# A change to a kernel

A Trainium2 kernel in Tile for eight cores. Each change is traced through the code before it is run; then its result is given, and at the end why.

## The inputs

From the reference program:

~~~python
kernel_name = 'mk_decoder_preln_d1_seqx_r4_385c3f'
~~~

The reference program's inputs, by name, type and shape, before any split over the cores:

~~~text
x: bfloat16 [8, 256, 512]
ctx_2048: bfloat16 [8, 256, 512]
L0_attn_Wq: bfloat16 [512, 512]
L0_attn_bq: bfloat16 [512]
L0_attn_Wk: bfloat16 [512, 512]
L0_attn_bk: bfloat16 [512]
L0_attn_Wv: bfloat16 [512, 512]
L0_attn_bv: bfloat16 [512]
L0_attn_Wo: bfloat16 [512, 512]
L0_attn_bo: bfloat16 [512]
L0_xattn_ssm_kernel: bfloat16 [32, 512]
L0_xattn_D: bfloat16 [32]
L0_ffn_w_router: bfloat16 [8, 512]
L0_ffn_w1: bfloat16 [8, 352, 512]
L0_ffn_w2: bfloat16 [8, 512, 352]
L0_ffn_w3: bfloat16 [8, 352, 512]
~~~

## The kernel

This version passes the check below.

~~~python
import math
import ml_dtypes
import numpy as np
import concourse.bass as bass
from concourse import mybir
BF = mybir.dt.bfloat16
F32 = mybir.dt.float32
ALU = mybir.AluOpType
ACT = mybir.ActivationFunctionType
AX = mybir.AxisListType
H, D, E = 16, 32, 512
NX, FE = 8, 352
OFF = [0, 8, 15, 21, 26, 30, 33, 35, 36]
def input_shard_spec():
    batch = (("core_a", "core_b", "hbm"), None, None)
    return {"x": batch, "ctx_2048": batch}
def _slopes():
    start = 2 ** (-(2 ** -(math.log2(H) - 3)))
    return [start * start**i for i in range(H)]
def _aug_rows():
    bf = ml_dtypes.bfloat16
    a = np.zeros((128, 4, 2, 128), np.float32)
    sl = np.asarray(_slopes(), np.float32)
    for g in range(4):
        for c in range(4):
            a[32 * g + c, c] = 1.0
            a[32 * g + 4 + c, c] = 1.0
            rest = (sl[4 * c + g] * np.arange(256, dtype=np.float32)).reshape(2, 128)
            for r in range(3):
                term = rest.astype(bf).astype(np.float32)
                a[32 * g + 8 + r, c] = term
                rest = rest - term
    return a.astype(bf)
def kernel(tc, ins, outs):
    nc = tc.nc
    out = outs[0]
    slopes = _slopes()
    from contextlib import ExitStack
    with ExitStack() as es:
        cst = es.enter_context(tc.tile_pool(name="cst", bufs=1))
        wts = es.enter_context(tc.tile_pool(name="wts", bufs=1))
        big = es.enter_context(tc.tile_pool(name="big", bufs=1))
        wk = es.enter_context(tc.tile_pool(name="wk", bufs=2))
        sm = es.enter_context(tc.tile_pool(name="sm", bufs=4))
        dr = es.enter_context(tc.tile_pool(name="dr", bufs=1, space=bass.MemoryType.DRAM))
        pp = es.enter_context(tc.tile_pool(name="pp", bufs=6, space=bass.MemoryType.PSUM))
        pa = es.enter_context(tc.tile_pool(name="pa", bufs=1, space=bass.MemoryType.PSUM))
        def ps(shape=(128, 512), dt=F32):
            return pp.tile(list(shape), dt, tag="ps", name="ps")
        xin = big.tile([128, 2, E], BF, name="xin", tag="xin")
        nc.sync.dma_start(out=xin[:], in_=ins["x"][0].rearrange("(t p) e -> p t e", p=128))
        xp = big.tile([128, 2, E], BF, name="xp")
        for t in range(2):
            nc.sync.dma_start(out=xp[:, t, :],
                              in_=ins["x"][0, t * 128 : (t + 1) * 128].rearrange("(h j) e -> j h e", j=8))
        kern = big.tile([32, 640], BF, name="kern")
        dcol = big.tile([32, 1], BF, name="dcol")
        nc.scalar.dma_start(out=kern[:, 128:640], in_=ins["L0_xattn_ssm_kernel"][:, :])
        nc.scalar.dma_start(out=dcol[:], in_=ins["L0_xattn_D"][:].rearrange("(h o) -> h o", o=1))
        nc.vector.memset(kern[:, 0:128], 0.0)
        nc.vector.tensor_add(kern[:, 128:129], kern[:, 128:129], dcol[:])
        kscr = dr.tile([32, 640], BF, name="kscr")
        nc.scalar.dma_start(out=kscr[:, :], in_=kern[:])
        aug_d = nc.inline_tensor(_aug_rows(), name="aug_rows")
        aug = cst.tile([128, 4, 2, 128], BF, name="aug")
        nc.scalar.dma_start(out=aug[:], in_=aug_d[:, :, :, :])
        bqk = cst.tile([128, 2, 4], BF, name="bqk")
        with nc.allow_non_contiguous_dma(reason="small bias columns"):
            nc.scalar.dma_start(out=bqk[:, 0, :], in_=ins["L0_attn_bq"][:].rearrange("(c p) -> p c", p=128))
            nc.scalar.dma_start(out=bqk[:, 1, :], in_=ins["L0_attn_bk"][:].rearrange("(c p) -> p c", p=128))
        bvb = cst.tile([128, E], BF, name="bvb")
        bob = cst.tile([128, E], BF, name="bob")
        nc.scalar.dma_start(out=bvb[:], in_=ins["L0_attn_bv"][:].partition_broadcast(128))
        nc.scalar.dma_start(out=bob[:], in_=ins["L0_attn_bo"][:].partition_broadcast(128))
        wrt = cst.tile([128, 4, NX], BF, name="wrt")
        with nc.allow_non_contiguous_dma(reason="small router"):
            for c in range(4):
                nc.scalar.dma_start(
                    out=wrt[:, c, :],
                    in_=ins["L0_ffn_w_router"][:, c * 128 : (c + 1) * 128].rearrange("e p -> p e"),
                )
        wqkvo = []
        for n in ("Wq", "Wk", "Wv"):
            w = wts.tile([128, 4, E], BF, name=n)
            nc.sync.dma_start_transpose(out=w[:], in_=ins["L0_attn_" + n][:, :])
            wqkvo.append(w)
        wq, wkk, wv = wqkvo
        ctxT = big.tile([128, 4, 256], BF, name="ctxT")
        nc.sync.dma_start_transpose(out=ctxT[:], in_=ins["ctx_2048"][0])
        wo = wts.tile([128, 4, E], BF, name="wo")
        nc.sync.dma_start_transpose(out=wo[:], in_=ins["L0_attn_Wo"][:, :])
        toep = big.tile([128, 32, 512], BF, name="toep", tag="toep")
        for h0 in range(0, 32, 4):
            src = kscr[h0 : h0 + 4, 1:513]
            src = bass.AP(tensor=src.tensor, offset=src.offset, ap=[[1, 128], [640, 4], [1, 512]])
            nc.gpsimd.dma_start(out=toep[:, h0 : h0 + 4, :], in_=src)
        ident = cst.tile([128, 128], BF, name="ident")
        nc.gpsimd.memset(ident[:], 1.0)
        nc.gpsimd.affine_select(out=ident[:], in_=ident[:], pattern=[[-1, 128]], compare_op=ALU.is_equal,
                                fill=0.0, base=0, channel_multiplier=1)
        flip = cst.tile([128, 128], BF, name="flip")
        nc.gpsimd.memset(flip[:], 1.0)
        nc.gpsimd.affine_select(out=flip[:], in_=flip[:], pattern=[[1, 128]], compare_op=ALU.is_equal,
                                fill=0.0, base=-127, channel_multiplier=1)
        cmask = cst.tile([128, 1, 128], BF, name="cmask")
        nc.gpsimd.memset(cmask[:], 0.0)
        nc.gpsimd.affine_select(out=cmask[:, 0, :], in_=cmask[:, 0, :], pattern=[[1, 128]], compare_op=ALU.is_ge,
                                fill=-1e30, base=0, channel_multiplier=-1)
        mhalf = cst.tile([128, 1], F32, name="mhalf")
        nc.gpsimd.memset(mhalf[:], -0.5)
        dist = cst.tile([128, 384], F32, name="dist")
        nc.gpsimd.iota(dist[:, 0:128], pattern=[[1, 128]], base=0, channel_multiplier=0,
                       allow_small_or_imprecise_dtypes=True)
        nc.gpsimd.iota(dist[:, 128:384], pattern=[[1, 256]], base=0, channel_multiplier=0,
                       allow_small_or_imprecise_dtypes=True)
        nc.gpsimd.affine_select(out=dist[:, 0:128], in_=dist[:, 0:128], pattern=[[-1, 128]], compare_op=ALU.is_ge,
                                fill=-1e30, base=0, channel_multiplier=1)
        nc.gpsimd.affine_select(out=dist[:, 128:384], in_=dist[:, 128:384], pattern=[[-1, 256]], compare_op=ALU.is_ge,
                                fill=-1e30, base=128, channel_multiplier=1)
        bias = cst.tile([128, H, 384], F32, name="bias")
        for h in range(H):
            nc.vector.tensor_scalar(bias[:, h, :], dist[:], float(slopes[h]), None, ALU.mult)
        def layernorm(src, dst):
            st = sm.tile([128, 6], F32, name="st", tag="st")
            mv = sm.tile([128, 2], F32, name="mv", tag="mv")
            ve = sm.tile([128, 1], F32, name="ve", tag="ve")
            rs = sm.tile([128, 1], F32, name="rs", tag="rs")
            nc.vector.bn_stats(st[:], src)
            nc.vector.bn_aggr(mv[:], st[:])
            nc.vector.tensor_scalar(ve[:], mv[:, 1:2], 1e-5, None, ALU.add)
            nc.gpsimd.tensor_tensor(rs[:], ve[:], mhalf[:], ALU.pow)
            nc.vector.tensor_scalar(dst, src, mv[:, 0:1], rs[:], ALU.subtract, ALU.mult)
        kT2 = big.tile([128, 4, 8, 32], BF, name="kT2", tag="kT2")
        for l2 in range(2):
            p = ps((128, 2, 32, 8))
            nc.tensor.matmul(p[:], lhsT=flip[:], rhs=ctxT[:, 2 * l2 : 2 * l2 + 2, :], start=True, stop=True)
            nc.scalar.copy(kT2[:, 2 * l2 : 2 * l2 + 2].rearrange("p l i h -> p l h i"), p[:])
        kv = big.tile([128, 4, 36, 32], BF, name="kv")
        for i in range(8):
            n = 8 - i
            nc.vector.tensor_tensor(
                kv[:, :, OFF[i] : OFF[i + 1], :],
                kT2[:, :, i:8, :],
                kT2[:, :, i : i + 1, :].to_broadcast([128, 4, n, 32]),
                ALU.mult,
            )
        y = big.tile([128, 4, 36, 32], BF, name="y")
        def conv_group(h0, nh, k):
            p = ps((128, 3, 4, 36))
            for hh in range(nh):
                h = h0 + hh
                for d in range(4):
                    nc.tensor.matmul(
                        p[:, hh, d:4, :],
                        lhsT=toep[:, h, d * 128 : (d + 1) * 128],
                        rhs=kv[:, 0 : 4 - d, :, h],
                        start=(d == 0),
                        stop=(d == 3),
                        skip_group_check=True,
                    )
            dst = y[:].rearrange("p l r h -> p h l r")[:, h0 : h0 + nh].rearrange("p h l r -> p h l r")
            if k % 2:
                nc.scalar.copy(dst, p[:, 0:nh])
            else:
                nc.vector.tensor_copy(dst, p[:, 0:nh])
        xb = big.tile([128, 2, E], F32, name="xb", tag="xb")
        xnT = big.tile([128, 4, 256], BF, name="xnT", tag="xnT")
        for t in range(2):
            xn = wk.tile([128, E], BF, name="xn", tag="lnout")
            layernorm(xin[:, t, :], xn[:])
            p = ps((128, 4, 128), BF)
            for c in range(4):
                nc.tensor.transpose(p[:, c, :], xn[:, c * 128 : (c + 1) * 128], ident[:])
            nc.scalar.copy(xnT[:, :, t * 128 : (t + 1) * 128], p[:])
        for t in range(2):
            nc.gpsimd.tensor_tensor(xb[:, t, :], xp[:, t, :], bob[:], ALU.add)
        qT = big.tile([128, 4, 256], BF, name="qT")
        kT = big.tile([128, 4, 256], BF, name="kT")
        bqkf = cst.tile([128, 2, 4], F32, name="bqkf")
        nc.vector.tensor_copy(bqkf[:], bqk[:])
        scale = 1.0 / math.sqrt(D)
        for w, dst, bi in ((wq, qT, 0), (wkk, kT, 1)):
            for c2 in range(2):
                p = ps((128, 2, 256))
                for cc in range(2):
                    c = 2 * c2 + cc
                    for k in range(4):
                        nc.tensor.matmul(p[:, cc, :], lhsT=w[:, k, c * 128 : (c + 1) * 128], rhs=xnT[:, k, :],
                                         start=(k == 0), stop=(k == 3), skip_group_check=True)
                for cc in range(2):
                    c = 2 * c2 + cc
                    nc.vector.tensor_scalar(dst[:, c, :], p[:, cc, :], bqkf[:, bi, c : c + 1],
                                            scale if bi == 0 else 1.0, ALU.add, ALU.mult)
        va = big.tile([128, 2, H, 33], BF, name="va")
        nc.gpsimd.memset(va[:, :, :, 32:33], 1.0)
        for t in range(2):
            p = ps()
            for k in range(4):
                nc.tensor.matmul(p[:], lhsT=xnT[:, k, t * 128 : (t + 1) * 128], rhs=wv[:, k, :],
                                 start=(k == 0), stop=(k == 3))
            nc.vector.tensor_tensor(va[:, t, :, 0:32], p[:].rearrange("p (h d) -> p h d", d=32),
                                    bvb[:].rearrange("p (h d) -> p h d", d=32), ALU.add)
        mneg = big.tile([128, 2, 4, 4], F32, name="mneg")
        mm = big.tile([128, 2, 4, 32], BF, name="mm")
        nc.gpsimd.memset(mm[:], 0.0)
        nc.gpsimd.memset(mm[:, :, :, 8:11], 1.0)
        mT = big.tile([128, 256], BF, name="mT")
        PT = big.tile([128, 3, 4, 4, 128], BF, name="PT")
        x1 = big.tile([128, 2, E], F32, name="x1")
        def attn_tile(t):
            nk = 128 * (t + 1)
            cs = 4 // (t + 1)
            for c0 in range(0, 4, cs):
                tiles = []
                for g in range(4):
                    p = ps((128, cs, nk))
                    tiles.append(p)
                for cc in range(cs):
                    for g in range(4):
                        r = slice(32 * g, 32 * g + 32)
                        nc.tensor.matmul(tiles[g][:, cc, :], lhsT=qT[r, c0 + cc, t * 128 : t * 128 + 128],
                                         rhs=kT[r, c0 + cc, 0:nk], start=True, stop=True, skip_group_check=True)
                for g in range(4):
                    for cc in range(cs):
                        c = c0 + cc
                        h = 4 * c + g
                        junk = wk.tile([128, 256], BF, name="junk")
                        nc.vector.tensor_tensor_reduce(
                            out=junk[:, 0:nk], in0=tiles[g][:, cc, :],
                            in1=bias[:, h, 0:128] if t == 0 else bias[:, h, 128:384],
                            scale=-1.0, scalar=3.0e38, op0=ALU.add, op1=ALU.min,
                            accum_out=mneg[:, t, g, c : c + 1])
            nc.vector.tensor_copy(mm[:, t, :, 0:4], mneg[:, t])
            nc.vector.tensor_tensor(mm[:, t, :, 4:8], mneg[:, t], mm[:, t, :, 0:4], ALU.subtract)
            p = ps((128, 128), BF)
            nc.tensor.transpose(p[:], mm[:, t].rearrange("p g r -> p (g r)"), ident[:])
            nc.vector.tensor_copy(mT[:, t * 128 : (t + 1) * 128], p[:])
            for kt in range(t + 1):
                slot = t + kt
                tiles = [ps((128, 4, 128)) for _ in range(4)]
                if kt == t:
                    for g in range(4):
                        nc.tensor.matmul(tiles[g][:], lhsT=ident[:], rhs=cmask[:].to_broadcast([128, 4, 128]),
                                         start=True, stop=False, skip_group_check=True)
                for c in range(4):
                    for g in range(4):
                        r = slice(32 * g, 32 * g + 32)
                        qs = slice(t * 128, t * 128 + 128)
                        nc.tensor.matmul(tiles[g][:, c, :], lhsT=kT[r, c, kt * 128 : kt * 128 + 128],
                                         rhs=qT[r, c, qs], start=(kt != t), stop=False, skip_group_check=True)
                        nc.tensor.matmul(tiles[g][:, c, :], lhsT=aug[r, c, kt, :],
                                         rhs=mT[r, qs], start=False, stop=True, skip_group_check=True)
                for g in range(4):
                    nc.scalar.activation(PT[:, slot, g], tiles[g][:], ACT.Exp)
            o = wk.tile([128, E], BF, name="o")
            for hb in range(2):
                p = ps((128, 8, 33))
                for hh in range(8):
                    h = 8 * hb + hh
                    c, g = h // 4, h % 4
                    for kt in range(t + 1):
                        nc.tensor.matmul(p[:, hh, :], lhsT=PT[:, t + kt, g, c, :], rhs=va[:, kt, h, :],
                                         start=(kt == 0), stop=(kt == t), skip_group_check=True)
                rc = sm.tile([128, 8, 1], F32, name="rc", tag="rc")
                nc.vector.reciprocal(rc[:], p[:, :, 32:33])
                nc.vector.tensor_tensor(o[:, hb * 256 : (hb + 1) * 256].rearrange("p (h d) -> p h d", d=32),
                                        p[:, :, 0:32], rc[:].to_broadcast([128, 8, 32]), ALU.mult)
            pT = ps((128, 4, 128), BF)
            for c in range(4):
                nc.tensor.transpose(pT[:, c, :], o[:, c * 128 : (c + 1) * 128], ident[:])
            oT = wk.tile([128, 4, 128], BF, name="oT")
            nc.scalar.copy(oT[:].rearrange("p c (j h) -> p c h j", j=8), pT[:].rearrange("p c (h j) -> p c h j", j=8))
            p = ps()
            for c in range(4):
                nc.tensor.matmul(p[:], lhsT=oT[:, c, :], rhs=wo[:, c, :], start=(c == 0), stop=(c == 3))
            nc.vector.tensor_tensor(x1[:, t, :], p[:], xb[:, t, :], ALU.add)
        attn_tile(0)
        attn_tile(1)
        k = 0
        for h0 in range(0, 32, 3):
            conv_group(h0, min(3, 32 - h0), k)
            k += 1
        w1T, w3T, w2T = [], [], []
        NW = 2 * 4 * FE + 3 * E
        wtail = big.tile([128, 3, NW], BF, name="wtail", tag="toep")
        for e in range(NX):
            if e < 5:
                wfull = wts.tile([128, NW], BF, name=f"wx{e}")[:]
            else:
                wfull = wtail[:, e - 5, :]
            t1 = wfull[:, 0 : 4 * FE].rearrange("p (k f) -> p k f", f=FE)
            t3 = wfull[:, 4 * FE : 8 * FE].rearrange("p (k f) -> p k f", f=FE)
            t2 = wfull[:, 8 * FE :].rearrange("p (k f) -> p k f", f=E)
            nc.sync.dma_start_transpose(out=t1[:], in_=ins["L0_ffn_w1"][e])
            nc.sync.dma_start_transpose(out=t3[:], in_=ins["L0_ffn_w3"][e])
            for j, f0 in enumerate((0, 128, 224)):
                nc.sync.dma_start_transpose(out=t2[:, j : j + 1, :], in_=ins["L0_ffn_w2"][e][:, f0 : f0 + 128])
            nc.gpsimd.memset(t2[0:32, 2, :], 0.0)
            w1T.append(t1)
            w3T.append(t3)
            w2T.append(t2)
        x2 = big.tile([128, 2, E], F32, name="x2", tag="xb")
        xn3T = big.tile([128, 4, 256], BF, name="xn3T", tag="xnT")
        cwB = big.tile([128, NX, 256], BF, name="cwB", tag="kT2")
        def xattn_tile(t):
            hs = slice(16 * t, 16 * t + 16)
            qn = wk.tile([128, E], BF, name="qn", tag="lnout")
            layernorm(x1[:, t, :], qn[:])
            p = ps((128, 4, 128), BF)
            for c in range(4):
                nc.tensor.transpose(p[:, c, :], qn[:, c * 128 : (c + 1) * 128], ident[:])
            q2 = wk.tile([128, 4, 8, 16], BF, name="q2")
            nc.scalar.copy(q2[:].rearrange("p l i h -> p l (i h)"), p[:])
            P = wk.tile([128, 4, 8, 8, 16], BF, name="P", bufs=1)
            for i in range(8):
                n = 8 - i
                nc.vector.tensor_tensor(P[:, :, i, i:8, :], y[:, :, OFF[i] : OFF[i + 1], hs],
                                        q2[:, :, i : i + 1, :].to_broadcast([128, 4, n, 16]), ALU.mult)
                if i < 7:
                    nc.vector.tensor_tensor(P[:, :, i + 1 : 8, i, :], y[:, :, OFF[i] + 1 : OFF[i + 1], hs],
                                            q2[:, :, i + 1 : 8, :], ALU.mult)
            pacc = ps()
            for l in range(4):
                for r in range(8):
                    nc.tensor.matmul(pacc[:, l * 128 : (l + 1) * 128], lhsT=P[:, l, r].rearrange("p j h -> p (j h)"),
                                     rhs=ident[:], start=(r == 0), stop=(r == 7), skip_group_check=True)
            nc.vector.tensor_tensor(x2[:, t, :], pacc[:], x1[:, t, :], ALU.add)
            xn3 = wk.tile([128, E], BF, name="xn3", tag="lnout")
            layernorm(x2[:, t, :], xn3[:])
            p = ps((128, 4, 128), BF)
            for c in range(4):
                nc.tensor.transpose(p[:, c, :], xn3[:, c * 128 : (c + 1) * 128], ident[:])
            ts_ = slice(t * 128, t * 128 + 128)
            nc.scalar.copy(xn3T[:, :, ts_], p[:])
            pl = ps((128, NX))
            for c in range(4):
                nc.tensor.matmul(pl[:], lhsT=xn3T[:, c, ts_], rhs=wrt[:, c, :], start=(c == 0), stop=(c == 3))
            lg = sm.tile([128, NX], F32, name="lg", tag="lg")
            nc.vector.tensor_copy(lg[:], pl[:])
            m8 = sm.tile([128, 8], F32, name="m8", tag="m8")
            nc.vector.max(m8[:], lg[:])
            nm = sm.tile([128, 1], F32, name="nm", tag="nm")
            nc.vector.tensor_scalar(nm[:], m8[:, 0:1], -1.0, None, ALU.mult)
            ex = sm.tile([128, NX], F32, name="ex", tag="ex")
            nc.scalar.activation(ex[:], lg[:], ACT.Exp, bias=nm[:])
            mk = sm.tile([128, NX], F32, name="mk", tag="mk")
            nc.vector.tensor_scalar(mk[:], lg[:], m8[:, 1:2], None, ALU.is_ge)
            nc.vector.tensor_mul(ex[:], ex[:], mk[:])
            sw = sm.tile([128, 1], F32, name="sw", tag="sw")
            nc.vector.reduce_sum(sw[:], ex[:], axis=AX.X)
            nc.vector.reciprocal(sw[:], sw[:])
            cw = sm.tile([128, NX], BF, name="cw", tag="cw")
            nc.vector.tensor_scalar(cw[:], ex[:], sw[:], None, ALU.mult)
            for e4 in range(2):
                p = ps((128, 4, 128))
                for ee in range(4):
                    e = 4 * e4 + ee
                    nc.tensor.matmul(p[:, ee, :], lhsT=cw[:, e : e + 1].to_broadcast([128, 128]), rhs=ident[:],
                                     start=True, stop=True, skip_group_check=True)
                nc.scalar.copy(cwB[:, 4 * e4 : 4 * e4 + 4, ts_], p[:])
        xattn_tile(0)
        xattn_tile(1)
        acc = [pa.tile([128, E], F32, name=f"acc{t}") for t in range(2)]
        for e in range(NX):
            gw = wk.tile([128, 3, 256], BF, name="gw", bufs=3)
            for j, f0 in enumerate((0, 128, 224)):
                p = ps((128, 2, 256))
                for k in range(4):
                    nc.tensor.matmul(p[:, 0, :], lhsT=w1T[e][:, k, f0 : f0 + 128], rhs=xn3T[:, k, :],
                                     start=(k == 0), stop=(k == 3), skip_group_check=True)
                for k in range(4):
                    nc.tensor.matmul(p[:, 1, :], lhsT=w3T[e][:, k, f0 : f0 + 128], rhs=xn3T[:, k, :],
                                     start=(k == 0), stop=(k == 3), skip_group_check=True)
                s = wk.tile([128, 256], BF, name="s", bufs=3)
                nc.scalar.activation(s[:], p[:, 0, :], ACT.Silu)
                nc.vector.tensor_tensor(gw[:, j, :], s[:], p[:, 1, :], ALU.mult)
                nc.vector.tensor_tensor(gw[:, j, :], gw[:, j, :], cwB[:, e, :], ALU.mult)
            for t in range(2):
                for j in range(3):
                    nc.tensor.matmul(acc[t][:], lhsT=gw[:, j, t * 128 : (t + 1) * 128], rhs=w2T[e][:, j, :],
                                     start=(e == 0 and j == 0), stop=(e == NX - 1 and j == 2))
        fin = big.tile([128, 2, E], BF, name="fin", tag="xin")
        for t in range(2):
            nc.vector.tensor_tensor(fin[:, t, :], acc[t][:], x2[:, t, :], ALU.add)
        every = dr.tile([128, 8, 2, E], BF, name="every")
        with tc.collective(replica_groups=[list(range(8))], shared_outs=[every[:]], sems=1) as cc:
            (recv,) = cc.sems
            inc = cc.remote_dma_broadcast_einops(every[:], fin[:], remote_sem=recv, repeat="R p t e -> S p R t e")
            cc.wait_inc(recv, inc, acquire=[every[:]])
        for b in range(8):
            for t in range(2):
                nc.sync.dma_start(out=out[b, t * 128 : (t + 1) * 128].rearrange("(h j) e -> j h e", j=8),
                                  in_=every[:, b, t, :])
~~~

## The check

Each version is built for the chip and then run in the instruction-level simulator with its race detector on. The run must end, and the outputs must be finite and agree with the reference within bounds. A version can fail by a data race, a semaphore race, a deadlock, NaN or inf, wrong values, a read of memory that it has not written, or a refusal by the build. The simulator fills memory that was never written with NaN and refuses most reads of bytes that still belong to an earlier tile. Tile gives a tile its slot at its first write; tiles of one tag take their slots in the order in which the code first writes them, while other ready work may be reordered; a deadlock over slots is found when the kernel is built. The race detector takes semaphore waits and drains, with what follows from them, as order. Queue order serves between TensorE's matmuls and transposes, except in the row-tile case below; on another engine it does not order a compute instruction's write after an earlier compute instruction's read, whatever the distance. It also counts as data races, when nothing orders them, two engines on one PSUM bank and 32-partition quadrant, reads included; two matmuls from different row tiles of one tiling mode into one bank and quadrant; and two Pool instructions in which different Q7 cores both read or both write the same 16 partitions, the cores being counted from each operand's start partition. A wait on an engine's compute instruction covers its earlier compute instructions. Most reads of SBUF or PSUM bytes last written under another tensor's name are refused, padding included.

## Change 1, to the kernel above

~~~diff
--- before.py
+++ after.py
@@ -3,6 +3,7 @@
 import numpy as np
 import concourse.bass as bass
 from concourse import mybir
+from concourse.libnrt import ArmIdentity, PhysicalAddress, get_dma_mask_from_physical
 BF = mybir.dt.bfloat16
 F32 = mybir.dt.float32
 ALU = mybir.AluOpType
@@ -43,71 +44,80 @@
         wk = es.enter_context(tc.tile_pool(name="wk", bufs=2))
         sm = es.enter_context(tc.tile_pool(name="sm", bufs=4))
         dr = es.enter_context(tc.tile_pool(name="dr", bufs=1, space=bass.MemoryType.DRAM))
-        pp = es.enter_context(tc.tile_pool(name="pp", bufs=6, space=bass.MemoryType.PSUM))
-        pa = es.enter_context(tc.tile_pool(name="pa", bufs=1, space=bass.MemoryType.PSUM))
+        pp = es.enter_context(tc.tile_pool(name="pp", bufs=8, space=bass.MemoryType.PSUM))
         def ps(shape=(128, 512), dt=F32):
             return pp.tile(list(shape), dt, tag="ps", name="ps")
         xin = big.tile([128, 2, E], BF, name="xin", tag="xin")
         nc.sync.dma_start(out=xin[:], in_=ins["x"][0].rearrange("(t p) e -> p t e", p=128))
+        wqkvo = {}
+        def load_w(n):
+            w = wts.tile([128, 4, E], BF, name=n)
+            nc.sync.dma_start_transpose(out=w[:], in_=ins["L0_attn_" + n][:, :])
+            wqkvo[n] = w
+        kern = big.tile([32, 640], BF, name="kern")
+        dcol = big.tile([32, 1], BF, name="dcol")
+        brow = cst.tile([1, 4, E], BF, name="brow")
+        wrow = cst.tile([8, E], BF, name="wrow")
+        aug_d = nc.inline_tensor(_aug_rows(), name="aug_rows")
+        aug = cst.tile([128, 4, 2, 128], BF, name="aug")
+        load_w("Wq")
+        for i, n in enumerate(("bq", "bk", "bv", "bo")):
+            nc.scalar.dma_start(out=brow[0:1, i, :], in_=ins["L0_attn_" + n][:].rearrange("(o e) -> o e", o=1))
+        nc.scalar.dma_start(out=kern[:, 128:640], in_=ins["L0_xattn_ssm_kernel"][:, :])
+        nc.scalar.dma_start(out=dcol[:], in_=ins["L0_xattn_D"][:].rearrange("(h o) -> h o", o=1))
+        nc.scalar.dma_start(out=wrow[:], in_=ins["L0_ffn_w_router"][:, :])
+        load_w("Wk")
+        ctxT = big.tile([128, 4, 256], BF, name="ctxT")
+        nc.sync.dma_start_transpose(out=ctxT[:], in_=ins["ctx_2048"][0])
+        nc.sync.dma_start(out=aug[:], in_=aug_d[:, :, :, :])
+        load_w("Wv")
+        nc.vector.memset(kern[:, 0:128], 0.0)
+        nc.vector.tensor_add(kern[:, 128:129], kern[:, 128:129], dcol[:])
+        kscr = dr.tile([32, 640], BF, name="kscr")
+        nc.sync.dma_start(out=kscr[:, :], in_=kern[:])
+        toep = big.tile([128, 32, 512], BF, name="toep", tag="toep")
+        def load_toep(h0, n):
+            src = kscr[h0 : h0 + n, 1:513]
+            src = bass.AP(tensor=src.tensor, offset=src.offset, ap=[[1, 128], [640, n], [1, 512]])
+            nc.sync.dma_start(out=toep[:, h0 : h0 + n, :], in_=src)
         xp = big.tile([128, 2, E], BF, name="xp")
         for t in range(2):
             nc.sync.dma_start(out=xp[:, t, :],
                               in_=ins["x"][0, t * 128 : (t + 1) * 128].rearrange("(h j) e -> j h e", j=8))
-        kern = big.tile([32, 640], BF, name="kern")
-        dcol = big.tile([32, 1], BF, name="dcol")
-        nc.scalar.dma_start(out=kern[:, 128:640], in_=ins["L0_xattn_ssm_kernel"][:, :])
-        nc.scalar.dma_start(out=dcol[:], in_=ins["L0_xattn_D"][:].rearrange("(h o) -> h o", o=1))
-        nc.vector.memset(kern[:, 0:128], 0.0)
-        nc.vector.tensor_add(kern[:, 128:129], kern[:, 128:129], dcol[:])
-        kscr = dr.tile([32, 640], BF, name="kscr")
-        nc.scalar.dma_start(out=kscr[:, :], in_=kern[:])
-        aug_d = nc.inline_tensor(_aug_rows(), name="aug_rows")
-        aug = cst.tile([128, 4, 2, 128], BF, name="aug")
-        nc.scalar.dma_start(out=aug[:], in_=aug_d[:, :, :, :])
-        bqk = cst.tile([128, 2, 4], BF, name="bqk")
-        with nc.allow_non_contiguous_dma(reason="small bias columns"):
-            nc.scalar.dma_start(out=bqk[:, 0, :], in_=ins["L0_attn_bq"][:].rearrange("(c p) -> p c", p=128))
-            nc.scalar.dma_start(out=bqk[:, 1, :], in_=ins["L0_attn_bk"][:].rearrange("(c p) -> p c", p=128))
-        bvb = cst.tile([128, E], BF, name="bvb")
-        bob = cst.tile([128, E], BF, name="bob")
-        nc.scalar.dma_start(out=bvb[:], in_=ins["L0_attn_bv"][:].partition_broadcast(128))
-        nc.scalar.dma_start(out=bob[:], in_=ins["L0_attn_bo"][:].partition_broadcast(128))
-        wrt = cst.tile([128, 4, NX], BF, name="wrt")
-        with nc.allow_non_contiguous_dma(reason="small router"):
-            for c in range(4):
-                nc.scalar.dma_start(
-                    out=wrt[:, c, :],
-                    in_=ins["L0_ffn_w_router"][:, c * 128 : (c + 1) * 128].rearrange("e p -> p e"),
-                )
-        wqkvo = []
-        for n in ("Wq", "Wk", "Wv"):
-            w = wts.tile([128, 4, E], BF, name=n)
-            nc.sync.dma_start_transpose(out=w[:], in_=ins["L0_attn_" + n][:, :])
-            wqkvo.append(w)
-        wq, wkk, wv = wqkvo
-        ctxT = big.tile([128, 4, 256], BF, name="ctxT")
-        nc.sync.dma_start_transpose(out=ctxT[:], in_=ins["ctx_2048"][0])
-        wo = wts.tile([128, 4, E], BF, name="wo")
-        nc.sync.dma_start_transpose(out=wo[:], in_=ins["L0_attn_Wo"][:, :])
-        toep = big.tile([128, 32, 512], BF, name="toep", tag="toep")
-        for h0 in range(0, 32, 4):
-            src = kscr[h0 : h0 + 4, 1:513]
-            src = bass.AP(tensor=src.tensor, offset=src.offset, ap=[[1, 128], [640, 4], [1, 512]])
-            nc.gpsimd.dma_start(out=toep[:, h0 : h0 + 4, :], in_=src)
+        load_w("Wo")
+        load_toep(0, 8)
+        load_toep(8, 8)
+        load_toep(16, 8)
+        load_toep(24, 8)
+        wq, wkk, wv, wo = (wqkvo[n] for n in ("Wq", "Wk", "Wv", "Wo"))
+        w13 = {}
+        w2c = {}
+        wtail = None
+        def load_w13(e0):
+            if e0 == 6:
+                v = wtail[:, 0 : 16 * FE].rearrange("p (a k f) -> p a k f", a=2, k=4)
+            else:
+                v = wts.tile([128, 2, 4, 2 * FE], BF, name=f"w13_{e0}")[:]
+            for a, n in enumerate(("L0_ffn_w1", "L0_ffn_w3")):
+                nc.sync.dma_start_transpose(out=v[:, a], in_=ins[n][e0 : e0 + 2].rearrange("e f h -> (e f) h"))
+            for e in (e0, e0 + 1):
+                w13[e] = [v[:, a, :, (e - e0) * FE : (e - e0 + 1) * FE] for a in range(2)]
+        def load_w2(e0):
+            if e0 == 4:
+                v = wtail[:, 16 * FE :].rearrange("p (a e f) -> p a e f", a=3, f=E)
+            else:
+                v = wts.tile([128, 3, 4, E], BF, name=f"w2_{e0}")[:]
+            rows = ins["L0_ffn_w2"][e0 : e0 + 4].rearrange("e h f -> (e h) f")
+            for j, f0 in enumerate((0, 128, 224)):
+                nc.sync.dma_start_transpose(out=v[:, j : j + 1].rearrange("p a e f -> p a (e f)"),
+                                            in_=rows[:, f0 : f0 + 128])
+            nc.gpsimd.memset(v[0:32, 2], 0.0)
+            for e in range(e0, e0 + 4):
+                w2c[e] = v[:, :, e - e0, :]
         ident = cst.tile([128, 128], BF, name="ident")
         nc.gpsimd.memset(ident[:], 1.0)
         nc.gpsimd.affine_select(out=ident[:], in_=ident[:], pattern=[[-1, 128]], compare_op=ALU.is_equal,
                                 fill=0.0, base=0, channel_multiplier=1)
-        flip = cst.tile([128, 128], BF, name="flip")
-        nc.gpsimd.memset(flip[:], 1.0)
-        nc.gpsimd.affine_select(out=flip[:], in_=flip[:], pattern=[[1, 128]], compare_op=ALU.is_equal,
-                                fill=0.0, base=-127, channel_multiplier=1)
-        cmask = cst.tile([128, 1, 128], BF, name="cmask")
-        nc.gpsimd.memset(cmask[:], 0.0)
-        nc.gpsimd.affine_select(out=cmask[:, 0, :], in_=cmask[:, 0, :], pattern=[[1, 128]], compare_op=ALU.is_ge,
-                                fill=-1e30, base=0, channel_multiplier=-1)
-        mhalf = cst.tile([128, 1], F32, name="mhalf")
-        nc.gpsimd.memset(mhalf[:], -0.5)
         dist = cst.tile([128, 384], F32, name="dist")
         nc.gpsimd.iota(dist[:, 0:128], pattern=[[1, 128]], base=0, channel_multiplier=0,
                        allow_small_or_imprecise_dtypes=True)
@@ -117,9 +127,15 @@
                                 fill=-1e30, base=0, channel_multiplier=1)
         nc.gpsimd.affine_select(out=dist[:, 128:384], in_=dist[:, 128:384], pattern=[[-1, 256]], compare_op=ALU.is_ge,
                                 fill=-1e30, base=128, channel_multiplier=1)
-        bias = cst.tile([128, H, 384], F32, name="bias")
-        for h in range(H):
-            nc.vector.tensor_scalar(bias[:, h, :], dist[:], float(slopes[h]), None, ALU.mult)
+        mhalf = cst.tile([128, 1], F32, name="mhalf")
+        nc.vector.memset(mhalf[:], -0.5)
+        ones = cst.tile([1, 256], BF, name="ones")
+        nc.vector.memset(ones[:], 1.0)
+        bias = big.tile([128, H, 384], F32, name="bias", tag="bias")
+        def bias_rows(h0, h1):
+            for h in range(h0, h1):
+                nc.vector.tensor_scalar(bias[:, h, :], dist[:], float(slopes[h]), None, ALU.mult)
+        bias_rows(0, 4)
         def layernorm(src, dst):
             st = sm.tile([128, 6], F32, name="st", tag="st")
             mv = sm.tile([128, 2], F32, name="mv", tag="mv")
@@ -130,40 +146,6 @@
             nc.vector.tensor_scalar(ve[:], mv[:, 1:2], 1e-5, None, ALU.add)
             nc.gpsimd.tensor_tensor(rs[:], ve[:], mhalf[:], ALU.pow)
             nc.vector.tensor_scalar(dst, src, mv[:, 0:1], rs[:], ALU.subtract, ALU.mult)
-        kT2 = big.tile([128, 4, 8, 32], BF, name="kT2", tag="kT2")
-        for l2 in range(2):
-            p = ps((128, 2, 32, 8))
-            nc.tensor.matmul(p[:], lhsT=flip[:], rhs=ctxT[:, 2 * l2 : 2 * l2 + 2, :], start=True, stop=True)
-            nc.scalar.copy(kT2[:, 2 * l2 : 2 * l2 + 2].rearrange("p l i h -> p l h i"), p[:])
-        kv = big.tile([128, 4, 36, 32], BF, name="kv")
-        for i in range(8):
-            n = 8 - i
-            nc.vector.tensor_tensor(
-                kv[:, :, OFF[i] : OFF[i + 1], :],
-                kT2[:, :, i:8, :],
-                kT2[:, :, i : i + 1, :].to_broadcast([128, 4, n, 32]),
-                ALU.mult,
-            )
-        y = big.tile([128, 4, 36, 32], BF, name="y")
-        def conv_group(h0, nh, k):
-            p = ps((128, 3, 4, 36))
-            for hh in range(nh):
-                h = h0 + hh
-                for d in range(4):
-                    nc.tensor.matmul(
-                        p[:, hh, d:4, :],
-                        lhsT=toep[:, h, d * 128 : (d + 1) * 128],
-                        rhs=kv[:, 0 : 4 - d, :, h],
-                        start=(d == 0),
-                        stop=(d == 3),
-                        skip_group_check=True,
-                    )
-            dst = y[:].rearrange("p l r h -> p h l r")[:, h0 : h0 + nh].rearrange("p h l r -> p h l r")
-            if k % 2:
-                nc.scalar.copy(dst, p[:, 0:nh])
-            else:
-                nc.vector.tensor_copy(dst, p[:, 0:nh])
-        xb = big.tile([128, 2, E], F32, name="xb", tag="xb")
         xnT = big.tile([128, 4, 256], BF, name="xnT", tag="xnT")
         for t in range(2):
             xn = wk.tile([128, E], BF, name="xn", tag="lnout")
@@ -172,12 +154,23 @@
             for c in range(4):
                 nc.tensor.transpose(p[:, c, :], xn[:, c * 128 : (c + 1) * 128], ident[:])
             nc.scalar.copy(xnT[:, :, t * 128 : (t + 1) * 128], p[:])
-        for t in range(2):
-            nc.gpsimd.tensor_tensor(xb[:, t, :], xp[:, t, :], bob[:], ALU.add)
+        bias_rows(4, 16)
+        flip = cst.tile([128, 128], BF, name="flip")
+        nc.gpsimd.memset(flip[:], 1.0)
+        nc.gpsimd.affine_select(out=flip[:], in_=flip[:], pattern=[[1, 128]], compare_op=ALU.is_equal,
+                                fill=0.0, base=-127, channel_multiplier=1)
+        cmask = cst.tile([128, 1, 128], BF, name="cmask")
+        nc.gpsimd.memset(cmask[:], 0.0)
+        nc.gpsimd.affine_select(out=cmask[:, 0, :], in_=cmask[:, 0, :], pattern=[[1, 128]], compare_op=ALU.is_ge,
+                                fill=-1e30, base=0, channel_multiplier=-1)
+        va = big.tile([128, 2, H, 33], BF, name="va")
+        nc.gpsimd.memset(va[:, :, :, 32:33], 1.0)
+        mneg = big.tile([128, 2, 4, 4], F32, name="mneg")
+        mm = big.tile([128, 2, 4, 32], BF, name="mm")
+        nc.gpsimd.memset(mm[:], 0.0)
+        nc.gpsimd.memset(mm[:, :, :, 8:11], 1.0)
         qT = big.tile([128, 4, 256], BF, name="qT")
         kT = big.tile([128, 4, 256], BF, name="kT")
-        bqkf = cst.tile([128, 2, 4], F32, name="bqkf")
-        nc.vector.tensor_copy(bqkf[:], bqk[:])
         scale = 1.0 / math.sqrt(D)
         for w, dst, bi in ((wq, qT, 0), (wkk, kT, 1)):
             for c2 in range(2):
@@ -186,35 +179,18 @@
                     c = 2 * c2 + cc
                     for k in range(4):
                         nc.tensor.matmul(p[:, cc, :], lhsT=w[:, k, c * 128 : (c + 1) * 128], rhs=xnT[:, k, :],
-                                         start=(k == 0), stop=(k == 3), skip_group_check=True)
-                for cc in range(2):
-                    c = 2 * c2 + cc
-                    nc.vector.tensor_scalar(dst[:, c, :], p[:, cc, :], bqkf[:, bi, c : c + 1],
-                                            scale if bi == 0 else 1.0, ALU.add, ALU.mult)
-        va = big.tile([128, 2, H, 33], BF, name="va")
-        nc.gpsimd.memset(va[:, :, :, 32:33], 1.0)
-        for t in range(2):
-            p = ps()
-            for k in range(4):
-                nc.tensor.matmul(p[:], lhsT=xnT[:, k, t * 128 : (t + 1) * 128], rhs=wv[:, k, :],
-                                 start=(k == 0), stop=(k == 3))
-            nc.vector.tensor_tensor(va[:, t, :, 0:32], p[:].rearrange("p (h d) -> p h d", d=32),
-                                    bvb[:].rearrange("p (h d) -> p h d", d=32), ALU.add)
-        mneg = big.tile([128, 2, 4, 4], F32, name="mneg")
-        mm = big.tile([128, 2, 4, 32], BF, name="mm")
-        nc.gpsimd.memset(mm[:], 0.0)
-        nc.gpsimd.memset(mm[:, :, :, 8:11], 1.0)
+                                         start=(k == 0), stop=False, skip_group_check=True)
+                    nc.tensor.matmul(p[:, cc, :], lhsT=brow[0:1, bi, c * 128 : (c + 1) * 128], rhs=ones[:],
+                                     start=False, stop=True, skip_group_check=True)
+                nc.scalar.activation(dst[:, 2 * c2 : 2 * c2 + 2, :], p[:], ACT.Copy, scale=scale if bi == 0 else 1.0)
         mT = big.tile([128, 256], BF, name="mT")
         PT = big.tile([128, 3, 4, 4, 128], BF, name="PT")
         x1 = big.tile([128, 2, E], F32, name="x1")
-        def attn_tile(t):
+        def row_max(t):
             nk = 128 * (t + 1)
             cs = 4 // (t + 1)
             for c0 in range(0, 4, cs):
-                tiles = []
-                for g in range(4):
-                    p = ps((128, cs, nk))
-                    tiles.append(p)
+                tiles = [ps((128, cs, nk)) for _ in range(4)]
                 for cc in range(cs):
                     for g in range(4):
                         r = slice(32 * g, 32 * g + 32)
@@ -232,9 +208,18 @@
                             accum_out=mneg[:, t, g, c : c + 1])
             nc.vector.tensor_copy(mm[:, t, :, 0:4], mneg[:, t])
             nc.vector.tensor_tensor(mm[:, t, :, 4:8], mneg[:, t], mm[:, t, :, 0:4], ALU.subtract)
+        def v_proj():
+            for t in range(2):
+                p = ps()
+                for k in range(4):
+                    nc.tensor.matmul(p[:], lhsT=xnT[:, k, t * 128 : (t + 1) * 128], rhs=wv[:, k, :],
+                                     start=(k == 0), stop=False)
+                nc.tensor.matmul(p[:], lhsT=ones[0:1, 0:128], rhs=brow[0:1, 2, :], start=False, stop=True)
+                nc.scalar.copy(va[:, t, :, 0:32], p[:].rearrange("p (h d) -> p h d", d=32))
+        def probs(t):
             p = ps((128, 128), BF)
             nc.tensor.transpose(p[:], mm[:, t].rearrange("p g r -> p (g r)"), ident[:])
-            nc.vector.tensor_copy(mT[:, t * 128 : (t + 1) * 128], p[:])
+            nc.scalar.copy(mT[:, t * 128 : (t + 1) * 128], p[:])
             for kt in range(t + 1):
                 slot = t + kt
                 tiles = [ps((128, 4, 128)) for _ in range(4)]
@@ -252,6 +237,7 @@
                                          rhs=mT[r, qs], start=False, stop=True, skip_group_check=True)
                 for g in range(4):
                     nc.scalar.activation(PT[:, slot, g], tiles[g][:], ACT.Exp)
+        def attn_out(t):
             o = wk.tile([128, E], BF, name="o")
             for hb in range(2):
                 p = ps((128, 8, 33))
@@ -272,36 +258,69 @@
             nc.scalar.copy(oT[:].rearrange("p c (j h) -> p c h j", j=8), pT[:].rearrange("p c (h j) -> p c h j", j=8))
             p = ps()
             for c in range(4):
-                nc.tensor.matmul(p[:], lhsT=oT[:, c, :], rhs=wo[:, c, :], start=(c == 0), stop=(c == 3))
-            nc.vector.tensor_tensor(x1[:, t, :], p[:], xb[:, t, :], ALU.add)
-        attn_tile(0)
-        attn_tile(1)
-        k = 0
-        for h0 in range(0, 32, 3):
-            conv_group(h0, min(3, 32 - h0), k)
-            k += 1
-        w1T, w3T, w2T = [], [], []
-        NW = 2 * 4 * FE + 3 * E
-        wtail = big.tile([128, 3, NW], BF, name="wtail", tag="toep")
-        for e in range(NX):
-            if e < 5:
-                wfull = wts.tile([128, NW], BF, name=f"wx{e}")[:]
+                nc.tensor.matmul(p[:], lhsT=oT[:, c, :], rhs=wo[:, c, :], start=(c == 0), stop=False)
+            nc.tensor.matmul(p[:], lhsT=ones[0:1, 0:128], rhs=brow[0:1, 3, :], start=False, stop=True)
+            nc.vector.tensor_tensor(x1[:, t, :], p[:], xp[:, t, :], ALU.add)
+        kT2 = big.tile([128, 4, 8, 32], BF, name="kT2", tag="kT2")
+        kv = big.tile([128, 4, 36, 32], BF, name="kv")
+        y = big.tile([128, 4, 36, 32], BF, name="y")
+        def ctx_pairs():
+            for l2 in range(2):
+                p = ps((128, 2, 32, 8))
+                nc.tensor.matmul(p[:], lhsT=flip[:], rhs=ctxT[:, 2 * l2 : 2 * l2 + 2, :], start=True, stop=True)
+                nc.scalar.copy(kT2[:, 2 * l2 : 2 * l2 + 2].rearrange("p l i h -> p l h i"), p[:])
+            for i in range(8):
+                n = 8 - i
+                nc.gpsimd.tensor_tensor(
+                    kv[:, :, OFF[i] : OFF[i + 1], :],
+                    kT2[:, :, i:8, :],
+                    kT2[:, :, i : i + 1, :].to_broadcast([128, 4, n, 32]),
+                    ALU.mult,
+                )
+        def conv_group(h0, nh, engine):
+            p = ps((128, 3, 4, 36))
+            for hh in range(nh):
+                h = h0 + hh
+                for d in range(4):
+                    nc.tensor.matmul(
+                        p[:, hh, d:4, :],
+                        lhsT=toep[:, h, d * 128 : (d + 1) * 128],
+                        rhs=kv[:, 0 : 4 - d, :, h],
+                        start=(d == 0),
+                        stop=(d == 3),
+                        skip_group_check=True,
+                    )
+            dst = y[:].rearrange("p l r h -> p h l r")[:, h0 : h0 + nh]
+            if engine == "act":
+                nc.scalar.copy(dst, p[:, 0:nh])
             else:
-                wfull = wtail[:, e - 5, :]
-            t1 = wfull[:, 0 : 4 * FE].rearrange("p (k f) -> p k f", f=FE)
-            t3 = wfull[:, 4 * FE : 8 * FE].rearrange("p (k f) -> p k f", f=FE)
-            t2 = wfull[:, 8 * FE :].rearrange("p (k f) -> p k f", f=E)
-            nc.sync.dma_start_transpose(out=t1[:], in_=ins["L0_ffn_w1"][e])
-            nc.sync.dma_start_transpose(out=t3[:], in_=ins["L0_ffn_w3"][e])
-            for j, f0 in enumerate((0, 128, 224)):
-                nc.sync.dma_start_transpose(out=t2[:, j : j + 1, :], in_=ins["L0_ffn_w2"][e][:, f0 : f0 + 128])
-            nc.gpsimd.memset(t2[0:32, 2, :], 0.0)
-            w1T.append(t1)
-            w3T.append(t3)
-            w2T.append(t2)
-        x2 = big.tile([128, 2, E], F32, name="x2", tag="xb")
+                nc.vector.tensor_copy(dst, p[:, 0:nh])
+        row_max(0)
+        ctx_pairs()
+        v_proj()
+        row_max(1)
+        load_w13(0)
+        load_w2(0)
+        load_w13(2)
+        probs(0)
+        load_w13(4)
+        attn_out(0)
+        probs(1)
+        for h0 in (0, 3, 6):
+            conv_group(h0, 3, "act")
+        attn_out(1)
+        for h0 in (9, 12):
+            conv_group(h0, 3, "act")
+        conv_group(15, 1, "act")
+        x2 = big.tile([128, 2, E], F32, name="x2")
         xn3T = big.tile([128, 4, 256], BF, name="xn3T", tag="xnT")
         cwB = big.tile([128, NX, 256], BF, name="cwB", tag="kT2")
+        wrt = cst.tile([128, 4, NX], BF, name="wrt")
+        p = ps((128, 4, NX), BF)
+        for c in range(4):
+            nc.tensor.transpose(p[:, c, :], wrow[:, c * 128 : (c + 1) * 128], ident[0:8, 0:8])
+        nc.vector.tensor_copy(wrt[:], p[:])
+        Pb = big.tile([128, 2, 4, 8, 8, 16], BF, name="P", tag="bias")
         def xattn_tile(t):
             hs = slice(16 * t, 16 * t + 16)
             qn = wk.tile([128, E], BF, name="qn", tag="lnout")
@@ -311,7 +330,7 @@
                 nc.tensor.transpose(p[:, c, :], qn[:, c * 128 : (c + 1) * 128], ident[:])
             q2 = wk.tile([128, 4, 8, 16], BF, name="q2")
             nc.scalar.copy(q2[:].rearrange("p l i h -> p l (i h)"), p[:])
-            P = wk.tile([128, 4, 8, 8, 16], BF, name="P", bufs=1)
+            P = Pb[:, t]
             for i in range(8):
                 n = 8 - i
                 nc.vector.tensor_tensor(P[:, :, i, i:8, :], y[:, :, OFF[i] : OFF[i + 1], hs],
@@ -359,17 +378,25 @@
                                      start=True, stop=True, skip_group_check=True)
                 nc.scalar.copy(cwB[:, 4 * e4 : 4 * e4 + 4, ts_], p[:])
         xattn_tile(0)
+        for h0 in (16, 19, 22, 25):
+            conv_group(h0, 3, "act")
+        conv_group(28, 2, "act")
+        conv_group(30, 2, "act")
+        wtail = big.tile([128, 32 * 512], BF, name="wtail", tag="toep")
+        wtail = wtail[:, 0 : 16 * FE + 12 * E]
+        load_w2(4)
+        load_w13(6)
         xattn_tile(1)
-        acc = [pa.tile([128, E], F32, name=f"acc{t}") for t in range(2)]
+        acc = [ps() for t in range(2)]
         for e in range(NX):
             gw = wk.tile([128, 3, 256], BF, name="gw", bufs=3)
             for j, f0 in enumerate((0, 128, 224)):
                 p = ps((128, 2, 256))
                 for k in range(4):
-                    nc.tensor.matmul(p[:, 0, :], lhsT=w1T[e][:, k, f0 : f0 + 128], rhs=xn3T[:, k, :],
+                    nc.tensor.matmul(p[:, 0, :], lhsT=w13[e][0][:, k, f0 : f0 + 128], rhs=xn3T[:, k, :],
                                      start=(k == 0), stop=(k == 3), skip_group_check=True)
                 for k in range(4):
-                    nc.tensor.matmul(p[:, 1, :], lhsT=w3T[e][:, k, f0 : f0 + 128], rhs=xn3T[:, k, :],
+                    nc.tensor.matmul(p[:, 1, :], lhsT=w13[e][1][:, k, f0 : f0 + 128], rhs=xn3T[:, k, :],
                                      start=(k == 0), stop=(k == 3), skip_group_check=True)
                 s = wk.tile([128, 256], BF, name="s", bufs=3)
                 nc.scalar.activation(s[:], p[:, 0, :], ACT.Silu)
@@ -377,17 +404,30 @@
                 nc.vector.tensor_tensor(gw[:, j, :], gw[:, j, :], cwB[:, e, :], ALU.mult)
             for t in range(2):
                 for j in range(3):
-                    nc.tensor.matmul(acc[t][:], lhsT=gw[:, j, t * 128 : (t + 1) * 128], rhs=w2T[e][:, j, :],
+                    nc.tensor.matmul(acc[t][:], lhsT=gw[:, j, t * 128 : (t + 1) * 128], rhs=w2c[e][:, j, :],
                                      start=(e == 0 and j == 0), stop=(e == NX - 1 and j == 2))
         fin = big.tile([128, 2, E], BF, name="fin", tag="xin")
         for t in range(2):
             nc.vector.tensor_tensor(fin[:, t, :], acc[t][:], x2[:, t, :], ALU.add)
-        every = dr.tile([128, 8, 2, E], BF, name="every")
-        with tc.collective(replica_groups=[list(range(8))], shared_outs=[every[:]], sems=1) as cc:
-            (recv,) = cc.sems
-            inc = cc.remote_dma_broadcast_einops(every[:], fin[:], remote_sem=recv, repeat="R p t e -> S p R t e")
-            cc.wait_inc(recv, inc, acquire=[every[:]])
-        for b in range(8):
-            for t in range(2):
-                nc.sync.dma_start(out=out[b, t * 128 : (t + 1) * 128].rearrange("(h j) e -> j h e", j=8),
-                                  in_=every[:, b, t, :])
+        land = dr.tile([8, 2, 128, E], BF, name="land")
+        phys = {ArmIdentity(k, n=128).logical: k for k in range(128)}
+        dst_rows = [land[:, t].rearrange("b (h j) e -> b j h e", j=8) for t in range(2)]
+        with tc.collective(replica_groups=[list(range(8))], shared_outs=[land[:]], sems=2) as cc:
+            for arm in tc.SwitchCoreId([mybir.EngineType.Pool], n=128):
+                me = arm.logical % 8
+                root = phys[arm.logical - me]
+                if me == 0:
+                    cc.wait_entry_barrier(synchronizes=[land[:]])
+                    counts = [bin(get_dma_mask_from_physical(phys[arm.logical + r], root)).count("1")
+                              for r in range(1, 8)]
+                    for t in range(2):
+                        cc.wait_inc(cc.sems[t], sum(counts), acquire=[land[:]])
+                else:
+                    pa = PhysicalAddress.from_phys(root, node_id=arm.node_id_4)
+                    for t in range(2):
+                        cc.remote_dma(dst_rows[t][me], fin[:, t, :], remote_sem=cc.sems[t], pid=pa.pnc,
+                                      routing_id=pa.rid, dma_engine_mask=get_dma_mask_from_physical(int(arm), root))
+        for t in range(2):
+            nc.scalar.dma_start(out=out[0, t * 128 : (t + 1) * 128].rearrange("(h j) e -> j h e", j=8),
+                                in_=fin[:, t, :])
+        nc.sync.dma_start(out=out[1:8].rearrange("b t e -> b (t e)"), in_=land[1:8].rearrange("b t p e -> b (t p e)"))
~~~

### Trace

1. The hunks in order.
- An import from `concourse.libnrt`.
- PSUM: `pp` goes from 6 to 8 slots and pool `pa` goes.
- Loads: bias rows `brow` [1,4,512], `wrow` [8,512], and `load_w`. `toep` comes through sync, 8 heads a time. `load_w13` takes experts in pairs and `load_w2` in fours.
- `mhalf` and `ones` are set on Vector, and `bias` moves to `big` under tag `bias`.
- The Q, K, V and output biases become one-row matmuls, with ACT evacuation for Q, K and V.
- `attn_tile` is split into `row_max`, `probs` and `attn_out`. The `kv` products go to Pool, and the convolutions are interleaved.
- `wrt` comes from PE transposes; `Pb` takes tag `bias`; `wtail` takes tag `toep` later; `acc` uses tag `ps`.
- The tail gathers to one root through `land`, with two semaphores and `SwitchCoreId`.

2. PSUM total: one tag with 8 slots of one bank each is 8 banks, against 6 + 2 before. Can the accumulators starve the tag? In the MLP the first writes run p(j=0), p(1), p(2), acc[0], acc[1], then p for e=1. A p tile is freed once ACT and Vector have read it, and none waits on an accumulator. The two accumulators stay live until `fin`, leaving 6 slots for three p tiles per expert. `row_max` and `probs` hold 4 tiles together, and their readers need no later tile of the tag. No cycle of slots appears.

3. SBUF per partition, in bytes. Before, the allocations that change were: `bias` 24576 in `cst`, `bvb` and `bob` 2048, P 8192, and five `wx` tiles of 8704 = 43520. Now: `brow` 4096, `wrow` 1024, `ones` 512, `bias` still 24576 (Pb needs 2·4·8·8·16·2 = 16384 and shares it), three `w13` of 11264 = 33792 and one `w2` of 12288. The old sum is 78336 and the new one 76288. The footprint shrinks by about 2 KB, so space closes.

4. Weight views. `load_w13(0)` writes v[:,0] as [128,4,704] from [704,512]. Expert 1 takes columns 352:704, and f0=224 reads to 352. For e0=6, `wtail[:, 0 : 16 * FE]` has 5632 = 2·4·704 elements. `load_w2(4)` takes the next 6144 = 3·4·512, so 11776 of the 16384 columns are used and the halves are disjoint. The calls are w13 at 0, 2, 4, 6 and w2 at 0, 4, so every expert has both. `wtail = None` is rebound before those two calls, and the closure reads the new binding. Chunk 2 repeats f 224:256 on partitions 0–31, and `nc.gpsimd.memset(v[0:32, 2], 0.0)` follows its writes in program order, a dependency that Tile tracks.

5. Does `wtail` overwrite `toep` early? Its first write, in `load_w2(4)`, is traced after `conv_group(30, 2, "act")`, the last reader of `toep`. The slot release depends on those matmuls. Those convolutions wait only on `toep`, `kv` and PSUM slots, so neither the sync queue nor the Pool memset blocks its own producer.

6. Convolution coverage: 0,3,6 give heads 0–8; 9,12 give 9–14; then 15. `xattn_tile(0)` reads `hs` = 0:16, all written. The second set 16,19,22,25 gives 16–27, then 28–29 and 30–31, traced before `xattn_tile(1)`. Nothing of `y` is read unwritten.

7. One-row bias matmuls. `lhsT=brow[0:1, bi, ...]` [1,128] with `ones` [1,256] adds the bias to each column of [128,256]. Then ACT.Copy with scale gives (q+b)·scale, the earlier ADD-then-MULT. In one p tile cc=1 begins with `start=True`, and by the Trainium skill's PSUM page that clears the written-bits of the whole bank; cc=0 has already taken its `stop=True` bias matmul, so no partial sum is lost.
Is a one-row matmul after a 128-row one a row-tile clash? Only one 32-row tile, at row 0, writes that bank, and the 128-row matmul is another tiling mode, so the listed pair of different row tiles of one mode does not arise.
For V and Wo, `ones[0:1, 0:128]` against a [1,512] row is right as well.

8. `wrt`: `wrow[:, c*128:(c+1)*128]` [8,128] with `ident[0:8, 0:8]` gives [128,8] bf16 at offset 16c bytes. Runs are even and word-aligned, so the two-slot rule for 2-byte transposes is met. Vector reads bf16 PSUM, which is legal. All 8 partitions come from one DMA.

9. Pool products: `kT2` and `kv` are SBUF with three free dimensions, so no PSUM operand reaches Pool. Every Pool operand starts at partition 0, so core k keeps partitions 16k onward and no two cores meet. `cwB` reuses tag `kT2` and waits for those products.

10. Tag `bias`: `Pb` is first written in `xattn_tile(0)`, after `row_max(1)` has read `bias`; the release covers those readers. For each t all (r,j) pairs are filled: i≤j by the first product, its mirror by the second. Tag `xnT` likewise waits for `v_proj`.

11. `toep`: kscr is written and read through sync. The DMA page of the Trainium skill says one queue does not order a dependent DMA, so a completion wait is required; `kscr` is a Tile DRAM tile and the source keeps `src.tensor`, so the dependency is tracked. The last element is 1+127+511 = 639, inside the row of 640. Descriptors stay far below 65,535 per engine.

12. Tail layout: partition p = 16j+h of `fin` goes to `land[me, t, h*8+j]` through "b (h j) e -> b j h e", which undoes the `xp` permutation. `land[1:8]` then copies straight to `out[1:8]`, and `out[0]` is written from the root's own `fin` with the same map.

13. Semaphores: each sender issues one remote DMA per t onto `sems[t]`. The root waits for the sum of seven mask popcounts, the full total, so no subset can satisfy it. The t=0 and t=1 transfers use separate semaphores. `acquire=[land[:]]` precedes the root's read. The collective's internals and the mask helper are not printed; whether increments equal the popcount rests on them.

14. Non-root cores: does anything write `land` there? No, yet their final DMA copies `land[1:8]` to their own `out`. That copy carries fill values, and their `out[0]` is another batch's result. Whether the check takes outputs from core 0 alone is not printed. `shared_outs=[land[:]]` gives the tile a writer in Tile's view, so the build has no reason to refuse the read. Step 13's gather makes sense only if the root's copy is the result. This stays open.

15. Weighing: the compute changes close on shapes, slots and order. The riskiest new access is the read of `land`, closed on the root by `cc.wait_inc(cc.sems[t], sum(counts), acquire=[land[:]])`. The remaining doubt is the non-root copy of unwritten `land`, which would show as NaN if those outputs count, and after it the increment count. The forecast is a pass.

Verdict before the run: it passes the check (chance of passing: 69 in 100).

### Result

The version produced NaN or inf.

~~~text
concourse.bass_interp.WorkerFailure: Worker process crashed during simulation: 7 (exit code 1), 8 (exit code 1)
Worker 7 raised bass_rust.NonfiniteError: land_1442 has 917504 nan elements, 100%
(The other workers' errors are in this exception's `raised`, and on stderr.)
~~~

## Trying a fix

Step 14 of the trace found it: the seven non-root cores read `land`, which only the root receives. The 917504 elements of `land_1442` are 7·2·128·512, exactly the slice `land[1:8]`, and 100% NaN means never written. The read belongs in the root's arm, after both `wait_inc` calls.

~~~diff
--- before.py
+++ after.py
@@ -423,4 +423,6 @@
                     for t in range(2):
                         cc.wait_inc(cc.sems[t], sum(counts), acquire=[land[:]])
+                    nc.gpsimd.dma_start(out=out[1:8].rearrange("b t e -> b (t e)"),
+                                        in_=land[1:8].rearrange("b t p e -> b (t p e)"))
                 else:
                     pa = PhysicalAddress.from_phys(root, node_id=arm.node_id_4)
@@ -431,3 +433,2 @@
             nc.scalar.dma_start(out=out[0, t * 128 : (t + 1) * 128].rearrange("(h j) e -> j h e", j=8),
                                 in_=fin[:, t, :])
-        nc.sync.dma_start(out=out[1:8].rearrange("b t e -> b (t e)"), in_=land[1:8].rearrange("b t p e -> b (t p e)"))
~~~

Only a root arm now reads `land`, and a dependent inside an arm waits for that arm's two counts. The copy issues from Pool, the engine that the switch covers. New risks are an ordinary DMA inside the collective's arm, and `out[1:8]` left unwritten on non-root cores should their outputs be checked. A wrong increment count could also have been hidden. A pass is somewhat more likely than not. Chance of passing: 66 in 100.

The patched version passed the check.

The run confirms that `land` may be read on the root alone and that an ordinary DMA may stand in the root's arm; the increment count also holds there. It was not run on a chip. The patch cures the fault and adds no extra order. It gives up the sync queue for this copy, and non-root `out[1:8]` stays unwritten. The cores' `out[0]` copy needs no change, since `fin` is written on all cores.

## Why change 1 failed

The deciding rule is the check's own: unwritten memory is NaN, and reading it is a failure apart from what the outputs hold. Before the change, the broadcast filled `every` on each core, so the output copies common to all cores had data to read.

After the change, the root's wait does not help the others. `cc.wait_inc` only declares a count; at the join the other arms are padded up to the largest total, so a non-root read is released with no data behind it.

On a chip the non-root cores would only copy stale bytes into their own `out[1:8]`, which the passing version leaves unwritten there, so only the checker objects.

The trace in hindsight. Step 14 named the read and then let it go: "This stays open". Step 15 added that it "would show as NaN if those outputs count". Both assumed that the NaN matters only in an output that is compared. The check lists "a read of memory that it has not written" as a failure of its own. Together with the code after the join, that settled a failure on every schedule. The patched version passes with `out[1:8]` unwritten on the other cores, so their full outputs were not what the check wanted.

Step 14 also treated `shared_outs=[land[:]]` as a reason the build would accept the read; accepting it in the dependency view puts no bytes there. Step 15 then ranked a certain fault as a doubt. Step 13's reasoning holds for the root only; it did not ask what releases the read on a core that makes no wait. Step 3's sums, 78336 and 76288, recount correctly, though its list leaves out the removed `bqk` and `bqkf`, a few bytes that only help.

To carry over. When a broadcast to all cores becomes a gather to one root, check each read of the landing buffer after the per-core switch on a non-root core: if nothing writes it there and it is a bf16 DRAM tile like `land`, the simulator stops on NaN whether or not that core's output counts.
